# A change to a kernel

A Trainium2 kernel in raw Bass. Each change is traced through the code before it is run; then its result is given, and at the end why.

## The inputs

The reference program's inputs, by name, type and shape:

~~~text
x: float32 [32, 56, 128]
ctx_1024: float32 [32, 1500, 128]
mask_BxSxS2_bk1: bool [32, 56, 1500]
g_xattn: float32 [2]
g_ffn: float32 [2]
L0_xattn_Wq: float32 [128, 128]
L0_xattn_Wk: float32 [128, 128]
L0_xattn_Wv: float32 [128, 128]
L0_xattn_Wp: float32 [128, 128]
L0_xattn_bp: float32 [128]
L0_xattn_lq1: float32 [4]
L0_xattn_lk1: float32 [4]
L0_xattn_lq2: float32 [4]
L0_xattn_lk2: float32 [4]
L0_xattn_subln_w: float32 [8]
L0_ffn_router_w: float32 [8, 128]
L0_ffn_router_b: float32 [8]
L0_ffn_w_up: float32 [8, 256, 128]
L0_ffn_w_down: float32 [8, 128, 256]
L0_ffn_shared_w_up: float32 [1, 256, 128]
L0_ffn_shared_w_down: float32 [1, 128, 256]
L1_xattn_Wq: float32 [128, 128]
L1_xattn_bq: float32 [128]
L1_xattn_Wk: float32 [128, 128]
L1_xattn_bk: float32 [128]
L1_xattn_Wv: float32 [128, 128]
L1_xattn_bv: float32 [128]
L1_xattn_Wo: float32 [128, 128]
L1_xattn_bo: float32 [128]
L1_ffn_w12: float32 [8, 512, 128]
L1_ffn_w3: float32 [8, 128, 256]
L1_ffn_gate_w: float32 [8, 128]
~~~

## The kernel

This version passes the check below. Parts that the changes do not touch are left out, as marked.

~~~python
import math
from contextlib import ExitStack
import numpy as np
import concourse.bass as bass
from concourse import mybir
F32 = mybir.dt.float32
F16 = mybir.dt.float16
U8 = mybir.dt.uint8
ALU = mybir.AluOpType
ACT = mybir.ActivationFunctionType
AX = mybir.AxisListType
B, SQ, D, SK = 32, 56, 128, 1500
TOKENS = B * SQ
TT = 2 * SQ
NTT = TOKENS // TT
CH = 4
NCH = NTT // CH
CW = CH * TT
VH, VD = 16, 8
KT = 125
NKT = SK // KT
THIRD = 4
NTHIRD = NKT // THIRD
TK = THIRD * KT
NE = 8
FF = 256
EPS = 1e-5
LAMBDA_INIT = 0.8 - 0.6 * math.exp(-0.3 * 4)
QK_UP = 64.0
EXP_SCALE = 1.0 / (QK_UP * QK_UP)
BIG = 32768.0
SLOTS = 3
HALF = 64
PAIRS = 4
KROWS = 48
PIECE = 112
class Layer:
    def __init__(self, name, heads, hd, masked):
        self.name = name
        self.heads, self.hd = heads, hd
# ... lines 41 to 43 left out
        self.masked = masked
# ... lines 45 to 48 left out
        self.pieces = self.tiles * NTHIRD
# ... lines 50 to 53 left out
WIDE = {"ident": 128, **{f"W{w}T{i}": D for i in range(2) for w in "qkvp"}, "routerT0": NE, "routerT1": NE,
        "headsel0": L0.group_heads, "headsel1": L1.group_heads}
ROWS = {"gates": 4, "lambdas": 16, "bp0": D, "bp1": D, "bq1": D, "bv1": D, "router_b": NE, "desc": NE}
def unpacked(buffer, widths):
    parts, start = {}, 0
    for name, width in widths.items():
        parts[name] = buffer[:, start:start + width]
        start += width
    return parts
def halves_first(ap):
    return ap.rearrange("p (h r x) -> p r h x", h=2, r=2)
def at_least(eng, sem, value):
    if isinstance(value, int) and value <= 0:
        return
    eng.wait_ge(sem, value)
def build(nc, a, out):
    ctx = ExitStack()
    with ctx:
        def sb(name, shape, dt=F32):
            return ctx.enter_context(nc.sbuf_tensor(name, shape, dt))
        def sem(name):
            return ctx.enter_context(nc.semaphore(name))
        score_ps = [ctx.enter_context(nc.psum_tensor(f"score_ps{i}", [128, 2, 512], F32)) for i in range(2)]
        max_ps = [ctx.enter_context(nc.psum_tensor(f"max_ps{i}", [128, 512], F32)) for i in range(2)]
        acc_ps = ctx.enter_context(nc.psum_tensor("acc_ps", [128, 512], F32))
        spare_ps = ctx.enter_context(nc.psum_tensor("spare_ps", [128, 512], F32))
        bank = [score_ps[0][:, 0, :], score_ps[0][:, 1, :], score_ps[1][:, 0, :], score_ps[1][:, 1, :],
                max_ps[0][:, :], max_ps[1][:, :], acc_ps[:, :], spare_ps[:, :]]
        X = sb("X", [TT, NTT, D])
# ... lines 83 to 91 left out
        lam = small["lambdas"]
        ident = small["ident"]
        ks_words = 2 * PAIRS * SK
        kstack = [sb(f"kstack{i}", [128, ks_words], F16) for i in range(SLOTS)]
        qstack = [sb(f"qstack{i}", [128, L0.cols], F16) for i in range(SLOTS)]
        vext = [sb(f"vext{i}", [KT, NKT, VH // 2, 32]) for i in range(SLOTS)]
        probs = [sb(f"probs{i}", [KT, 2 * 896]) for i in range(2)]
        ctx_in = sb("ctx_in", [KT, NKT, D])
        ctxT = sb("ctxT", [128, 2, SK], F16)
        w_parts = sb("w_parts", [128, 2, 2, 2, D], F16)
        khl = sb("khl", [128, 2, SK], F16)
        qh = sb("qh", [128, TOKENS], F16)
        ql = sb("ql", [128, TOKENS], F16)
        qrows = sb("qrows", [128, PAIRS, SQ], F16)
        mask_in = sb("mask_in", [128, SK], U8)
        out_sb = sb("out_sb", [128, L0.o_cols])
        max_part = sb("max_part", [128, 16, NTHIRD])
        neg_max = sb("neg_max", [128, 16])
        max_rows = sb("max_rows", [16, 2, 128], F16)
        turned = sb("turned", [SQ, 2, 512])
        rden = sb("rden", [SQ, 2, 4, 4])
        heads_out = sb("heads_out", [SQ, 2, VH, VD])
        attn = sb("attn", [SQ, VH, VD])
        attn_sq = sb("attn_sq", [SQ, VH, VD])
        rms = sb("rms", [SQ, 2, VH])
        attn_n = sb("attn_n", [SQ, VH, VD])
        s_in = sem("inputs_loaded")
        s_set = sem("vector_setup")
        s_tanh = sem("tanh_done")
        loads = [(X[:, :, :], a["x"].rearrange("(t p) d -> p t d", p=TT)), (rows[:, :], a["rows"].partition_broadcast(128)),
                 (columns[:, :], a["columns"]), (wide[:, :], a["wide"])]
        lam_s = sb("lam_s", [128, 8])
        lam_t = sb("lam_t", [128, 8])
        with nc.Block() as block:
            @block.sync
            def _(sp):
                for dst, src in loads:
                    sp.dma_start(dst, src).then_inc(s_in, 16)
            @block.gpsimd
            def _(pool):
                for i in range(SLOTS):
                    nc.gpsimd.memset(vext[i][:, :, :, :], 0.0).then_inc(s_set, 1)
                pool.wait_ge(s_set, SLOTS)
                for i in range(SLOTS):
                    for h in range(2):
                        nc.gpsimd.memset(vext[i][:, :, :, 16 * h + VD:16 * h + VD + 1], 1.0)
                nc.gpsimd.memset(neg_half[:, :], -0.5)
                nc.gpsimd.memset(qrows[:, :, :], 0.0)
                nc.gpsimd.memset(mask_in[:, :], 0)
            @block.vector
            def _(dve):
# ... lines 143 to 145 left out
                link(nc.vector.tensor_tensor(lam_t[:, 4:8], lam[:, 8:12], lam[:, 12:16], ALU.mult))
                nc.vector.reduce_sum(lam_s[:, 0:2], lam_t[:, :].rearrange("p (a b) -> p a b", a=2), AX.X).then_inc(s_tanh, 1)
                dve.wait_ge(s_tanh, 3)
                link(nc.vector.tensor_tensor(lam_s[:, 4:5], lam_s[:, 3:4], lam_s[:, 2:3], ALU.subtract))
                link(nc.vector.tensor_scalar(lam_s[:, 5:6], lam_s[:, 4:5], -LAMBDA_INIT, None, ALU.add))
                link(nc.vector.tensor_scalar(small["WpT0"][:, :], small["WpT0"][:, :], small["subln"][:, :],
                                             1.0 - LAMBDA_INIT, ALU.mult, ALU.mult))
                for i in range(2):
                    link(nc.vector.tensor_scalar(small[f"WpT{i}"][:, :], small[f"WpT{i}"][:, :], tg[:, i:i + 1], None, ALU.mult))
                    link(nc.vector.tensor_scalar(small[f"bp{i}"][:, :], small[f"bp{i}"][:, :], tg[:, i:i + 1], None, ALU.mult))
                    for w in range(2):
                        weight = small[f"W{'kv'[w]}T{i}"][:, :]
                        high, low = w_parts[:, i, w, 0, :], w_parts[:, i, w, 1, :]
                        link(nc.vector.tensor_scalar(weight, weight, QK_UP, None, ALU.mult))
                        if i == 0 and w == 0:
                            weight = halves_first(weight)
                            high, low = (x.rearrange("p (r h x) -> p r h x", r=2, h=2) for x in (high, low))
                        link(nc.vector.tensor_copy(high, weight))
                        link(nc.vector.tensor_tensor(low, weight, high, ALU.subtract))
                link(nc.vector.tensor_scalar(small["bk1"][:, :], small["bk1"][:, :], QK_UP, None, ALU.mult))
            @block.scalar
            def _(act):
                act.wait_ge(s_tanh, 1)
                nc.scalar.activation(lam_s[:, 2:4], lam_s[:, 0:2], ACT.Exp).then_inc(s_tanh, 1)
                nc.scalar.activation(tg[:, :], tg[:, :], ACT.Tanh).then_inc(s_tanh, 1)
        q_dram = nc.dram_tensor("q_parts", (2, D, TOKENS), F16).ap()
        k_dram = nc.dram_tensor("k_parts", (B, 2, D, SK), F16).ap()
        ctx_dram = nc.dram_tensor("context_parts", (B, D, 2, SK), F16).ap()
        T = dict(nc=nc, a=a, q_dram=q_dram, k_dram=k_dram, ctx_dram=ctx_dram, sem=sem, bank=bank, score_ps=score_ps, max_ps=max_ps, acc_ps=acc_ps, spare_ps=spare_ps,
                 X=X, XnT=XnT, attnT=attnT, ident=ident, neg_half=neg_half, tg=tg, small=small, kstack=kstack,
                 qstack=qstack, vext=vext, probs=probs, ctx_in=ctx_in, ctxT=ctxT, w_parts=w_parts, khl=khl, qh=qh, ql=ql,
                 qrows=qrows, mask_in=mask_in, out_sb=out_sb, max_part=max_part,
                 neg_max=neg_max, max_rows=max_rows, turned=turned, rden=rden, heads_out=heads_out, attn=attn, attn_sq=attn_sq,
                 rms=rms, attn_n=attn_n, neg_lam=lam_s[0:SQ, 5:6], keep=keep, sb=sb, ctx=ctx)
        for L in (L0, L1):
            for kind in ("context", "mask"):
                T[f"{L.name}_{kind}_loaded"] = sem(f"{L.name}_{kind}_loaded")
        normalise(T, "norm0", 0)
        attend(T, L0)
        normalise(T, "norm0f", None, projected=0)
        feed_forward(T, 0)
        normalise(T, "norm1", 1)
        attend(T, L1)
        normalise(T, "norm1f", None, projected=1)
        feed_forward(T, 1)
        s_out = sem("result_stored")
        with nc.Block() as block:
            @block.sync
            def _(sp):
                sp.dma_start(out.rearrange("(t p) d -> p t d", p=TT), X[:, :, :]).then_inc(s_out, 16)
                sp.wait_ge(s_out, 16)
def apart(eng):
    eng.nop(nofuse=True)
def chain(eng, s):
    count = [0]
    def link(instruction):
        count[0] += 1
        instruction.then_inc(s, 1)
        eng.wait_ge(s, count[0])
    return link
def carve(words, start, shape):
    n = int(np.prod(shape))
    flat = words[:, 2 * start:2 * (start + n)].bitcast(F32)
    if len(shape) == 1:
        return flat
    if len(shape) == 2:
        return flat.rearrange("p (a b) -> p a b", a=shape[0])
    return flat.rearrange("p (a b c) -> p a b c", a=shape[0], b=shape[1])
def load_context(sp, T, L, n):
    loaded = T[L.name + "_context_loaded"]
    if L.masked:
        sp.dma_start(T["ctxT"][:, :, :], T["ctx_dram"][bass.ds(n, 1), :, :, :].rearrange("b d a k -> (b d) a k")).then_inc(loaded, 16)
    else:
        sp.dma_start(T["ctx_in"][:, :, :],
                     T["a"]["ctx"][bass.ds(n, 1), :, :].rearrange("b (t p) d -> (b p) t d", p=KT)).then_inc(loaded, 16)
def load_mask(sp, T, L, n):
    for r in range(2):
        sp.dma_start(T["mask_in"][HALF * r:HALF * r + SQ, :],
                     T["a"]["mask"][bass.ds(n * SQ, SQ), :]).then_inc(T[L.name + "_mask_loaded"], 16)
def normalise(T, tag, layer, projected=None):
    nc, a, sem, bank = T["nc"], T["a"], T["sem"], T["bank"]
    X, XnT, ident, small = T["X"], T["XnT"], T["ident"], T["small"]
    xn = carve(T["kstack"][1][0:TT, :], 0, [NTT, D])
    xsq = [carve(T["kstack"][2][0:TT, :], CH * D * i, [CH, D]) for i in range(2)]
    st = carve(T["kstack"][2][0:TT, :], 2 * CH * D, [6, NTT])
    keep = T["keep"]
    if projected is not None:
        s_po = sem(tag + "_output_projected")
    s_cent = sem(tag + "_centred")
    s_sq = sem(tag + "_squared")
    s_sum2 = sem(tag + "_squares_summed")
    s_var = sem(tag + "_variance_ready")
    s_rstd = sem(tag + "_rstd_ready")
    s_xn = sem(tag + "_normalised")
    s_xt = sem(tag + "_transposed")
    s_xnt = sem(tag + "_xnt_ready")
    if layer is not None:
        s_qn = sem(tag + "_queries_projected")
        s_qs = sem(tag + "_queries_scaled")
# ... lines 245 to 249 left out
    with nc.Block() as block:
# ... lines 251 to 253 left out
            def _(sp):
                up, down = expert_weights(T, projected)
                sp.dma_start(up, a[f"wup{projected}"]).then_inc(s_w, 16)
                sp.dma_start(down, a[f"wdn{projected}"]).then_inc(s_w, 16)
        if layer is not None:
            @block.sync
            def _(sp):
                load_context(sp, T, (L0, L1)[layer], 0)
                if layer == 1:
                    load_mask(sp, T, L1, 0)
                sp.wait_ge(s_qh, NCH)
                sp.dma_start(T["q_dram"][0, :, :], T["qh"][:, :]).then_inc(s_qd, 16)
                sp.wait_ge(s_ql, NCH)
                sp.dma_start(T["q_dram"][1, :, :], T["ql"][:, :]).then_inc(s_qd, 16)
        @block.vector
        def _(dve):
            link = chain(dve, sem(tag + "_chain"))
            def wide(v):
                return v.unsqueeze(2).to_broadcast([TT, CH, D])
            def centre(c):
                x = X[:, CH * c:CH * c + CH, :]
                s = [st[:, k, CH * c:CH * c + CH] for k in range(2)]
                if projected is not None:
                    dve.wait_ge(s_po, c + 1)
                    link(nc.vector.tensor_tensor(x, bank[4 + c][0:TT, :].rearrange("p (t d) -> p t d", t=CH), x, ALU.add))
                link(nc.vector.reduce_sum(s[0], x, AX.X))
                link(nc.vector.tensor_scalar(s[1], s[0], 1.0 / D, None, ALU.mult))
                nc.vector.tensor_tensor(xn[:, CH * c:CH * c + CH, :], x, wide(s[1]), ALU.subtract).then_inc(s_cent, 1)
            def variance(c):
                s = [st[:, k, CH * c:CH * c + CH] for k in range(6)]
                dve.wait_ge(s_sq, c + 1)
                nc.vector.reduce_sum(s[2], xsq[c % 2][:, :, :], AX.X).then_inc(s_sum2, 1)
                dve.wait_ge(s_sum2, c + 1)
                nc.vector.tensor_scalar(s[3], s[2], 1.0 / D, EPS, ALU.mult, ALU.add).then_inc(s_var, 1)
            centre(0)
            for c in range(1, NCH):
# ... lines 290 to 294 left out
            if layer == 1:
                for c in range(NCH):
# ... lines 297 to 300 left out
                    link(nc.vector.tensor_tensor(dst, ps, bq, ALU.add))
                    nc.vector.tensor_tensor(dst, dst, wide(keep[:, CH * c:CH * c + CH]), ALU.mult).then_inc(s_qs, 1)
            for c in range(NCH):
                dve.wait_ge(s_qh, c + 1)
                nc.vector.tensor_tensor(T["ql"][:, CW * c:CW * c + CW], bank[c][:, 0:CW],
                                        T["qh"][:, CW * c:CW * c + CW], ALU.subtract).then_inc(s_ql, 1)
        @block.gpsimd
        def _(pool):
            for c in range(NCH):
                pool.wait_ge(s_var, c + 1)
                nc.gpsimd.tensor_tensor(st[:, 4, CH * c:CH * c + CH], st[:, 3, CH * c:CH * c + CH],
                                        T["neg_half"][0:TT, 0:CH], ALU.pow).then_inc(s_rstd, 1)
                pool.wait_ge(s_rstd, c + 1)
                xm = xn[:, CH * c:CH * c + CH, :]
                nc.gpsimd.tensor_tensor(xm, xm, st[:, 4, CH * c:CH * c + CH].unsqueeze(2).to_broadcast([TT, CH, D]),
                                        ALU.mult).then_inc(s_xn, 1)
            if layer is not None:
                bias = small[f"bp{layer}"][0:TT, :].unsqueeze(1).to_broadcast([TT, CH, D])
                for c in range(NCH):
                    x = X[:, CH * c:CH * c + CH, :]
                    pool.wait_ge(s_cent, c + 1)
                    nc.gpsimd.tensor_tensor(x, x, bias, ALU.add)
        @block.tensor
# ... lines 324 to 351 left out
        def _(act):
# ... lines 353 to 357 left out
            for c in range(NCH):
                act.wait_ge(s_xt, c + 1)
                nc.scalar.activation(XnT[:, CW * c:CW * c + CW], bank[c][:, 0:CW], ACT.Copy).then_inc(s_xnt, 1)
            if layer is None:
                return
            if layer == 0:
# ... lines 364 to 367 left out
            for c in range(NCH):
                act.wait_ge(s_qt, c + 1)
                nc.scalar.activation(T["qh"][:, CW * c:CW * c + CW], bank[c][:, 0:CW], ACT.Copy).then_inc(s_qh, 1)
def attend(T, L):
    nc, a, sem, ident, small = T["nc"], T["a"], T["sem"], T["ident"], T["small"]
    score_ps, max_ps, acc_ps, spare_ps = T["score_ps"], T["max_ps"], T["acc_ps"], T["spare_ps"]
    probs, ctx_in, ctxT, khl, vext = T["probs"], T["ctx_in"], T["ctxT"], T["khl"], T["vext"]
    qrows, mask_in, out_sb = T["qrows"], T["mask_in"], T["out_sb"]
    max_part, neg_max, max_rows = T["max_part"], T["neg_max"], T["max_rows"]
    turned, rden, heads_out, attn, attn_sq, rms, attn_n = (T[k] for k in ("turned", "rden", "heads_out", "attn", "attn_sq", "rms", "attn_n"))
    layer = 0 if L is L0 else 1
    GD, GC, H = L.group_dims, L.group_cols, L.halves
    K_WORDS = PAIRS * SK
    kstack = [T["kstack"][i][:, 0:K_WORDS].rearrange("p (c k) -> p c k", c=PAIRS) for i in range(SLOTS)]
    mask_f = [T["kstack"][i][:, K_WORDS:K_WORDS + SK] for i in range(SLOTS)]
    big_eye = T["kstack"][0][:, K_WORDS + SK:K_WORDS + SK + 448]
    qstack = [T["qstack"][i][:, 0:PAIRS * GC].rearrange("p (c q) -> p c q", c=PAIRS) for i in range(SLOTS)]
    Wk, Wv = ([T["w_parts"][:, layer, w, part, :] for part in range(2)] for w in range(2))
    S = L.heads // VH
    s_const = sem(L.name + "_constant_rows")
    s_ctx, s_mask = T[L.name + "_context_loaded"], T[L.name + "_mask_loaded"]
    s_ks = [sem(f"{L.name}_kstack_filled{i}") for i in range(SLOTS)]
    s_qr = sem(L.name + "_query_rows_loaded")
    s_kd = [sem(f"{L.name}_key_part_stored{i}") for i in range(2)]
    if L.masked:
        s_big = sem(L.name + "_mask_converted")
    else:
        s_cst = sem(L.name + "_context_parts_stored")
        s_ctxT = sem(L.name + "_ctxT_high_ready")
        s_cl = sem(L.name + "_ctxT_low_ready")
    s_mrow = [sem(f"{L.name}_maximum_rows_filled{i}") for i in range(SLOTS)]
    s_kh = sem(L.name + "_key_high_ready")
    s_kl = sem(L.name + "_key_low_ready")
    s_v = sem(L.name + "_values_ready")
    s_qs = sem(L.name + "_qstack_ready")
    s_ready = sem(L.name + "_spare_filled")
    s_turned = sem(L.name + "_turned_output_ready")
    s_rden = sem(L.name + "_reciprocals_ready")
    s_at = sem(L.name + "_attnT_ready")
    s_scores = sem(L.name + "_scores_ready")
    s_exp = sem(L.name + "_probs_ready")
    s_av = sem(L.name + "_weighted_values_done")
    s_piece = sem(L.name + "_max_scores_ready")
    s_red = sem(L.name + "_max_reduced")
    s_neg = sem(L.name + "_negative_max_ready")
    s_mr = sem(L.name + "_max_split")
    s_os = sem(L.name + "_output_copied")
    s_attn = sem(L.name + "_attention_normalised")
    CONST = 16 * (2 * SLOTS + (2 if L.masked else 0))
    K_INC = 16 * 6
    Q_INC = 16 * 6
    M_INC = 16 * 4 * L.parts
    LAST = NKT - 1
# ... lines 421 to 432 left out
    AHEAD = 5
# ... lines 434 to 441 left out
    LEAD = {"T": 3, "K": 3, "V": 2, "M": 1, "F": -1, "A": -1}
    def at_step(n, t, side):
        return [(kind, n + LEAD[kind], i) for (kind, i), place in where.items()
                if place == (t, side) and 0 <= n + LEAD[kind] < B]
    def searched(n, t, k):
        if 2 * k >= per_step:
            return []
        d, place = (1, early + t * per_step) if t < NKT - AHEAD else (2, (t - NKT + AHEAD) * per_step)
        return [("P", n + d, place + 2 * k + r) for r in range(2)] if n + d < B else []
# ... lines 451 to 457 left out
    spare_count = {user: k for k, user in enumerate(first_preps + [user for user in order if user[0] != "P"])}
    def room(user):
        if user in place_of:
            return rooms[place_of[user] % len(rooms)]
        return first_banks[first_preps.index(user) % len(first_banks)]
    def drained(user):
        kind, n, i = user
        if kind == "T":
            return s_cl, NTHIRD * n + i + 1
        if kind == "K":
            return s_kl, NTHIRD * n + i + 1
        return {"V": (s_v, NTHIRD * n + i + 1), "M": (s_mr, n + 1), "P": (s_red, n * L.pieces + i + 1),
                "F": (s_turned, n * L.uses_f + i + 1), "A": (s_at, n + 1)}[kind]
    def piece(p):
        r, third, c, i = p % 2, p // 2 % NTHIRD, p // (2 * NTHIRD) % PAIRS, p // (2 * NTHIRD * PAIRS)
        return r, third, c, i, (i * 2 + r) * PAIRS + c
    with nc.Block() as block:
        @block.sync
        def _(sp):
            def constant_rows():
                for i in range(SLOTS):
                    for r in range(2):
                        row = HALF * r + KROWS
                        sp.dma_start(kstack[i][row:row + 2, :, :],
                                     a["ones_rows"].unsqueeze(1).to_broadcast([2, PAIRS, SK])).then_inc(s_const, 16)
                if L.masked:
                    for r in range(2):
                        sp.dma_start(big_eye[HALF * r:HALF * r + SQ, :].rearrange("q (c x) -> q c x", c=PAIRS),
                                     a["big_ident"].unsqueeze(1).to_broadcast([SQ, PAIRS, PIECE])).then_inc(s_const, 16)
            def load_q(n):
                if n == 0:
                    sp.wait_ge(T[f"queries_stored{layer}"], 32)
                at_least(sp, s_qs, n)
                for r in range(2):
                    for k, part in enumerate((0, 1, 0)):
                        row = HALF * r + GD * k
                        sp.dma_start(qrows[row:row + GD, :, :],
                                     T["q_dram"][part, HALF * r:HALF * r + HALF, n * SQ:n * SQ + SQ]
                                     .rearrange("(c d) q -> d c q", c=PAIRS)).then_inc(s_qr, 16)
            def store_context(n):
                sp.wait_ge(s_cl, NTHIRD * (n + 1))
                sp.dma_start(T["ctx_dram"][n:n + 1, :, :, :].rearrange("b d a k -> (b d) a k"),
                             ctxT[:, :, :]).then_inc(s_cst, 16)
            def store_k(n):
                for part in range(2):
                    sp.wait_ge((s_kh, s_kl)[part], NTHIRD * (n + 1))
                    sp.dma_start(T["k_dram"][n:n + 1, part, :, :].rearrange("b d k -> (b d) k"),
                                 khl[:, part, :]).then_inc(s_kd[part], 16)
            def fill_k(n):
                at_least(sp, s_scores, (n - 2) * NKT * H)
                for part, blocks in ((0, (0, 1)), (1, (2,))):
                    sp.wait_ge(s_kd[part], 16 * (n + 1))
                    for k in blocks:
                        for r in range(2):
                            row = HALF * r + GD * k
                            sp.dma_start(kstack[n % SLOTS][row:row + GD, :, :],
                                         T["k_dram"][n:n + 1, part, HALF * r:HALF * r + HALF, :]
                                         .rearrange("b (c d) k -> (b d) c k", c=PAIRS)).then_inc(s_ks[n % SLOTS], 16)
            def fill_m(n):
                sp.wait_ge(s_mr, n + 1)
                for part in range(2):
                    for r in range(2):
                        row = HALF * r + KROWS + part
                        for i in range(L.parts):
                            u = (i * 2 + r) * PAIRS
                            sp.dma_start(qstack[n % SLOTS][row:row + 1, :, PIECE * i:PIECE * (i + 1)],
                                         max_rows[u:u + PAIRS, part, 0:PIECE]).then_inc(s_mrow[n % SLOTS], 16)
            def next_context(n):
                if n >= B:
                    return
                if L.masked:
                    sp.wait_ge(s_v, NTHIRD * n)
                load_context(sp, T, L, n)
            def next_mask(n):
                if L.masked:
                    sp.wait_ge(s_big, n)
                    load_mask(sp, T, L, n)
            def prologue():
                load_q(0)
                constant_rows()
                for n in range(3):
                    if not L.masked:
                        store_context(n)
                    if n < 2 or not L.masked:
                        next_context(n + 1)
                    store_k(n)
                    if n < 2:
                        fill_k(n)
                        load_q(n + 1)
                        next_mask(n + 1)
                fill_m(0)
            prologue()
            for n in range(B):
                if n + 2 < B:
                    fill_k(n + 2)
                if n + 3 < B:
                    load_q(n + 3)
                    next_mask(n + 3)
                    if L.masked:
                        next_context(n + 3)
                if n + 1 < B:
                    fill_m(n + 1)
                if n + 3 < B:
                    if not L.masked:
                        store_context(n + 3)
                        next_context(n + 4)
# ... lines 564 to 566 left out
        LINKS = 2 * S + (8 if L is L0 else 0)
        def turned_view(x, h):
            return turned[:, :, 0:256 * S].rearrange("q i (s a j e) -> q i s a j e", s=S, a=2, j=4)[:, :, x, h, :, :]
        @block.gpsimd
        def _(pool):
            sel = small[f"headsel{layer}"]
            rows = HALF + KROWS
            def prepare(n):
                at_least(pool, s_scores, (n - 2) * NKT * H)
                pool.wait_ge(s_qr, Q_INC * (n + 1))
                nc.gpsimd.tensor_tensor(
                    qstack[n % SLOTS][0:rows, :, :].rearrange("r c (h q) -> r c h q", q=SQ),
                    qrows[0:rows, :, :].unsqueeze(2).to_broadcast([rows, PAIRS, L.group_heads, SQ]),
                    sel[0:rows, :].unsqueeze(1).unsqueeze(3).to_broadcast([rows, PAIRS, L.group_heads, SQ]), ALU.mult).then_inc(s_qs, 1)
                if L.masked:
                    pool.wait_ge(s_mask, 32 * (n + 1))
                    nc.gpsimd.tensor_scalar(mask_f[n % SLOTS][0:HALF + SQ, :], mask_in[0:HALF + SQ, :], -BIG, None, ALU.mult).then_inc(s_big, 1)
            def finish(n):
                count = [0]
                def link(instruction):
                    count[0] += 1
                    instruction.then_inc(s_chain, 1)
                    pool.wait_ge(s_chain, (n - 1) * LINKS + count[0])
                pool.wait_ge(s_rden, n * 2)
                for h in range(2):
                    for x in range(S):
                        ins = nc.gpsimd.tensor_tensor(
                            heads_out[:, x, :, :].rearrange("q (i j a) d -> q i j a d", i=2, a=2)[:, :, :, h, :],
                            turned_view(x, h)[:, :, :, 16 * h:16 * h + VD],
                            rden[:, h, 0:2 * S, :].rearrange("q (i s) j -> q i s j", i=2)[:, :, x, :].unsqueeze(3).to_broadcast([SQ, 2, 4, VD]),
                            ALU.mult)
                        link(ins)
                if L is L0:
                    link(nc.gpsimd.tensor_scalar(attn[:, :, :], heads_out[:, 1, :, :], T["neg_lam"], None, ALU.mult))
                    link(nc.gpsimd.tensor_tensor(attn[:, :, :], attn[:, :, :], heads_out[:, 0, :, :], ALU.add))
                    link(nc.gpsimd.tensor_tensor(attn_sq[:, :, :], attn[:, :, :], attn[:, :, :], ALU.mult))
                    for w in (4, 2, 1):
                        link(nc.gpsimd.tensor_tensor(attn_sq[:, :, 0:w], attn_sq[:, :, 0:w], attn_sq[:, :, w:2 * w], ALU.add))
                    link(nc.gpsimd.tensor_scalar(rms[:, 0, :], attn_sq[:, :, 0], 1.0 / VD, EPS, ALU.mult, ALU.add))
                    link(nc.gpsimd.tensor_tensor(rms[:, 1, :], rms[:, 0, :], T["neg_half"][0:SQ, 0:VH], ALU.pow))
                    nc.gpsimd.tensor_tensor(attn_n[:, :, :], attn[:, :, :], rms[:, 1, :].unsqueeze(2).to_broadcast([SQ, VH, VD]),
                                            ALU.mult).then_inc(s_attn, 1)
                else:
                    nc.gpsimd.tensor_tensor(attn_n[:, :, :].rearrange("q h d -> q (h d)"),
                                            heads_out[:, 0, :, :].rearrange("q h d -> q (h d)"),
                                            small["bv1"][0:SQ, :], ALU.add).then_inc(s_attn, 1)
            prepare(0)
            prepare(1)
# ... lines 615 to 621 left out
        def _(pe):
            def wait_for_room(user):
                k = place_of[user]
                if k >= len(rooms):
                    pe.wait_ge(*drained(order[k - len(rooms)]))
            def use(user):
# ... lines 628 to 637 left out
                if kind == "K":
# ... lines 639 to 642 left out
                    for k, (w, x) in enumerate(((0, 0), (1, 0), (0, 1))):
                        last = nc.tensor.matmul(spare_ps[:, 0:TK], Wk[w], ctxT[:, x, TK * i:TK * i + TK], start=k == 0, stop=k == 2)
                    last.then_inc(s_ready, 1)
                if kind == "V":
                    for t in range(THIRD):
                        c = TK * i + KT * t
                        for k, (x, w) in enumerate(((0, 0), (0, 1), (1, 0))):
                            last = nc.tensor.matmul(spare_ps[0:KT, D * t:D * t + D], ctxT[:, x, c:c + KT], Wv[w],
                                                    start=k == 0, stop=k == 2)
                    last.then_inc(s_ready, 1)
                if kind == "M":
                    pe.wait_ge(s_neg, n + 1)
                    nc.tensor.transpose(spare_ps[0:L.tiles, 0:PIECE], neg_max[0:PIECE, 0:L.tiles], ident[0:PIECE, 0:PIECE]).then_inc(s_ready, 1)
                if kind == "F":
                    pe.wait_ge(s_os, n + 1)
                    for b in range(2 * S):
                        k = (i * 2 * S + b) * SQ
                        last = nc.tensor.transpose(spare_ps[0:SQ, 128 * b:128 * b + 128], out_sb[:, k:k + SQ], ident[:, :])
                    last.then_inc(s_ready, 1)
                if kind == "A":
                    pe.wait_ge(s_attn, n + 1)
                    nc.tensor.transpose(spare_ps[:, 0:SQ], attn_n[:, :, :].rearrange("q h d -> q (h d)"), ident[0:SQ, 0:SQ]).then_inc(s_ready, 1)
            def search(pair):
                for _, n, p in pair:
                    if p == 0:
                        pe.wait_ge(s_ks[n % SLOTS], K_INC * (n // SLOTS + 1))
                        pe.wait_ge(s_qs, n + 1)
                        if L.masked:
                            pe.wait_ge(s_big, n + 1)
                    r, third, c, i, _ = piece(p)
                    if L.masked:
                        wait_for_room(("P", n, p))
                        nc.tensor.matmul(room(("P", n, p))[0:PIECE, 0:TK], big_eye[HALF * r:HALF * r + SQ, 0:PIECE],
                                         mask_f[n % SLOTS][HALF * r:HALF * r + SQ, TK * third:TK * third + TK],
                                         start=True, stop=False, skip_group_check=True)
                for _, n, p in pair:
                    r, third, c, i, _ = piece(p)
                    rows = slice(HALF * r, HALF * r + KROWS)
                    if not L.masked:
                        wait_for_room(("P", n, p))
                    nc.tensor.matmul(room(("P", n, p))[0:PIECE, 0:TK], qstack[n % SLOTS][rows, c, PIECE * i:PIECE * (i + 1)],
                                     kstack[n % SLOTS][rows, c, TK * third:TK * third + TK],
                                     start=not L.masked, stop=True, skip_group_check=True).then_inc(s_piece, 1)
            def scores(n, t, h):
                number = (n * NKT + t) * H + h
                at_least(pe, s_exp, number - 1)
                if t == 0 and h == 0:
                    pe.wait_ge(s_mrow[n % SLOTS], M_INC * (n // SLOTS + 1))
                buf = score_ps[(t * H + h) % 2]
                keys = slice(KT * t, KT * t + KT)
                if L.masked:
                    for r in range(2):
                        nc.tensor.matmul(buf[0:KT, r, 0:448], mask_f[n % SLOTS][HALF * r:HALF * r + SQ, keys],
                                         big_eye[HALF * r:HALF * r + SQ, :], start=True, stop=False, skip_group_check=True)
                here = PAIRS // H
                for k in range(here):
                    for r in range(2):
                        rows = slice(HALF * r, HALF * r + KROWS + 2)
                        last = nc.tensor.matmul(buf[0:KT, r, GC * k:GC * (k + 1)], kstack[n % SLOTS][rows, h * here + k, keys],
                                                qstack[n % SLOTS][rows, h * here + k, :], start=not L.masked, stop=True,
                                                skip_group_check=True)
                last.then_inc(s_scores, 1)
            def weigh(n, t, i):
                if i == 0:
                    pe.wait_ge(s_exp, (n * NKT + t + 1) * H)
                    if t == 0:
                        at_least(pe, s_os, n)
                        pe.wait_ge(s_v, NTHIRD * (n + 1))
                for j in range(4):
                    u = 4 * i + j
                    moving = probs[t % 2][:, 0:S * 896].rearrange("k (s c) -> k s c", s=S)[:, :, TT * u:TT * u + TT]
                    last = nc.tensor.matmul(
                        acc_ps[32 * j:32 * j + 32, TT * S * i:TT * S * (i + 1)].rearrange("p (s c) -> p s c", s=S),
                        vext[n % SLOTS][:, t, u, :], moving, start=(t == 0 and i == 0), stop=(t == LAST),
                        skip_group_check=True)
                if i == 1:
# ... lines 719 to 753 left out
        def _(act):
            def drain(user):
# ... lines 756 to 760 left out
                if kind == "T":
                    if i == 0:
                        at_least(act, s_cst, 16 * n)
                    nc.scalar.activation(ctxT[:, 0, TK * i:TK * i + TK], spare_ps[:, 0:TK], ACT.Copy).then_inc(s_ctxT, 1)
                if kind == "K":
                    if i == 0:
                        at_least(act, s_kd[0], 16 * n)
                    if L is L0:
                        nc.scalar.activation(khl[:, 0, TK * i:TK * i + TK], spare_ps[:, 0:TK], ACT.Copy).then_inc(s_kh, 1)
                    else:
                        nc.scalar.activation(khl[:, 0, TK * i:TK * i + TK], spare_ps[:, 0:TK], ACT.Identity,
# ... lines 772 to 783 left out
            def exps(n, t, h):
                number = (n * NKT + t) * H + h
                act.wait_ge(s_scores, number + 1)
                if h == 0:
                    at_least(act, s_av, n * NKT + t - 1)
                nc.scalar.activation(probs[t % 2][:, 896 * h:896 * h + 896].rearrange("k (b c) -> k b c", b=2),
                                     score_ps[(t * H + h) % 2][0:KT, :, 0:448], ACT.Exp, scale=EXP_SCALE).then_inc(s_exp, 1)
            def copy_output(n):
                act.wait_ge(s_av, n * NKT)
                nc.scalar.activation(out_sb[:, 0:L.o_cols], acc_ps[:, 0:L.o_cols], ACT.Copy).then_inc(s_os, 1)
            for user in first_preps:
                drain(user)
# ... lines 796 to 807 left out
        def _(dve):
            def drain(user):
# ... lines 810 to 814 left out
                if kind == "T":
                    k = slice(TK * i, TK * i + TK)
                    dve.wait_ge(s_ctxT, NTHIRD * n + i + 1)
                    nc.vector.tensor_tensor(ctxT[:, 1, k], spare_ps[:, 0:TK], ctxT[:, 0, k], ALU.subtract).then_inc(s_cl, 1)
                if kind == "K":
                    dve.wait_ge(s_kh, NTHIRD * n + i + 1)
                    if i == 0:
                        at_least(dve, s_kd[1], 16 * n)
                    if L is L0:
                        nc.vector.tensor_tensor(khl[:, 1, TK * i:TK * i + TK], spare_ps[:, 0:TK],
                                                khl[:, 0, TK * i:TK * i + TK], ALU.subtract).then_inc(s_kl, 1)
                    else:
                        nc.vector.scalar_tensor_tensor(khl[:, 1, TK * i:TK * i + TK], spare_ps[:, 0:TK], small["bk1"][:, :],
                                                       khl[:, 0, TK * i:TK * i + TK], ALU.add, ALU.subtract).then_inc(s_kl, 1)
                if kind == "M":
                    high, low = max_rows[0:L.tiles, 0, 0:PIECE], max_rows[0:L.tiles, 1, 0:PIECE]
                    nc.vector.tensor_scalar(high, spare_ps[0:L.tiles, 0:PIECE], 1.0 / BIG, None, ALU.mult).then_inc(s_high, 1)
                    dve.wait_ge(s_high, n + 1)
                    nc.vector.scalar_tensor_tensor(low, high, -BIG, spare_ps[0:L.tiles, 0:PIECE],
                                                   ALU.mult, ALU.add).then_inc(s_mr, 1)
            def reciprocals(n):
                dve.wait_ge(s_turned, n * L.uses_f)
                for h in range(2):
                    t5 = turned[:, :, 0:256 * S].rearrange("q i (s a j e) -> q i s a j e", s=S, a=2, j=4)
                    nc.vector.reciprocal(rden[:, h, 0:2 * S, :].rearrange("q (i s) j -> q i s j", i=2),
                                         t5[:, :, :, h, :, 16 * h + VD]).then_inc(s_rden, 1)
            def reduce_piece(user):
                _, n, p = user
                r, third, c, i, u = piece(p)
                if p == 0:
                    at_least(dve, s_neg, n)
                dve.wait_ge(s_piece, n * L.pieces + p + 1)
                nc.vector.reduce_max(max_part[0:PIECE, u, third:third + 1], room(user)[0:PIECE, 0:TK], AX.X).then_inc(s_red, 1)
                if p == L.pieces - 1:
                    dve.wait_ge(s_red, (n + 1) * L.pieces)
                    nc.vector.tensor_reduce(neg_max[0:PIECE, 0:L.tiles], max_part[0:PIECE, 0:L.tiles, :], AX.X, ALU.max,
                                            negate=True).then_inc(s_neg, 1)
            for user in first_preps:
                drain(user)
            for p in range(L.pieces):
                reduce_piece(("P", 0, p))
            drain(("M", 0, 0))
            for p in range(early):
                reduce_piece(("P", 1, p))
            for n in range(B):
                for t in range(NKT):
                    for user in searched(n, t, 0):
                        reduce_piece(user)
# ... lines 863 to 871 left out
def expert_weights(T, layer):
    NX = NE + 1 if layer == 0 else NE
    up = carve(T["kstack"][0][:, :], 0, [NX, FF * (1 + layer)])
    down = carve(T["kstack"][1][:, :], NTT * D, [NX, FF // 128, D])
    return up, down
def feed_forward(T, layer):
    nc, a, sem, bank, X, XnT, small = T["nc"], T["a"], T["sem"], T["bank"], T["X"], T["XnT"], T["small"]
    NX = NE + 1 if layer == 0 else NE
    UP = FF * (1 if layer == 0 else 2)
    NF = FF // 128
    gated = layer == 1
    UB = 2 if gated else 3
    DB = 2 if gated else 3
    HS = 4 if gated else 6
# ... lines 886 to 907 left out
    AHEAD = 2
    def makes_parts(c, e):
        if not isinstance(c, int):
            return [], []
        return [e + AHEAD] if e + AHEAD < NX else [], [e] if 1 <= e < NCH else []
# ... lines 913 to 916 left out
    row = T["probs"][1][0:TT, :]
# ... lines 918 to 921 left out
        s_mask = sem(n + "mask_loaded")
# ... lines 923 to 926 left out
    with nc.Block() as block:
        if layer == 0:
            @block.sync
            def _(sp):
                src = a["mask"].rearrange("(t p) k -> p t k", p=TT)
                for c in range(NCH):
                    if c:
                        sp.wait_ge(s_all, c * CH)
                    for t in range(CH):
                        sp.dma_start(mask_row[t], src[:, CH * c + t, :]).then_inc(s_mask, 16)
        def before_hidden(c, u):
            return c * NX + (u - HS) // NF + 1
        def steps(eng, body):
            body(0)
            with eng.Fori(1, NCH) as c:
                body(c)
# ... lines 943 to 949 left out
            def project(ps, c, e, row):
                for k, (w, x) in enumerate(((0, 0), (1, 0), (0, 1))):
                    last = nc.tensor.matmul(ps[:, 0:CW], wup_parts[e][w][:, row:row + 128], x_parts[x][:, bass.ds(c * CW, CW)],
                                            start=k == 0, stop=k == 2)
                return last
# ... lines 955 to 970 left out
            def down(c, e):
                number = c * NX + e
                pe.wait_ge(s_hid, (number + 1) * NF)
                at_least(pe, s_tmp, number - DB + 1)
                for t in range(CH):
                    for f in range(NF):
                        last = nc.tensor.matmul(bank[4 + e % DB - (0 if gated else 1)][0:TT, D * t:D * t + D],
                                                hidden[(e * NF + f) % HS][:, TT * t:TT * t + TT], wdn[:, e, f, :],
                                                start=f == 0, stop=f == NF - 1)
                last.then_inc(s_dn, 1)
            def chunk(c):
                for e in range(NX):
                    up(c, e)
                    if e:
                        down(c, e - 1)
                down(c, NX - 1)
# ... lines 987 to 989 left out
            def token_high(c):
                nc.scalar.activation(x_parts[0][:, CW * c:CW * c + CW], XnT[:, CW * c:CW * c + CW], ACT.Copy).then_inc(s_xh, 1)
            def weight_high(e):
                nc.scalar.activation(wup_parts[e][0], wup[:, e, :], ACT.Copy, scale=QK_UP).then_inc(s_wh, 1)
# ... lines 994 to 1017 left out
        def _(dve):
            link = chain(dve, sem(n + "chain"))
            def over(v):
                return v.unsqueeze(2).to_broadcast([TT, NTT, NE])
            def token_low(c):
                k = slice(CW * c, CW * c + CW)
                dve.wait_ge(s_xh, c + 1)
                nc.vector.tensor_tensor(x_parts[1][:, k], XnT[:, k], x_parts[0][:, k], ALU.subtract).then_inc(s_xl, 1)
            def weight_low(e):
                dve.wait_ge(s_wh, e + 1)
                nc.vector.scalar_tensor_tensor(wup_parts[e][1], wup[:, e, :], QK_UP, wup_parts[e][0],
                                               ALU.mult, ALU.subtract).then_inc(s_wl, 1)
            token_low(0)
            for e in range(AHEAD):
# ... lines 1032 to 1058 left out
            def take(c, e):
                number = c * NX + e
                dve.wait_ge(s_dn, number + 1)
                w = comb[:, bass.ds(c * CH, CH), e:e + 1].to_broadcast([TT, CH, D])
                at_least(dve, s_acc, number - DB + 1)
                nc.vector.tensor_tensor(tmp[e % DB][:, :, :],
                                        bank[4 + e % DB - (0 if gated else 1)][0:TT, :].rearrange("p (t d) -> p t d", t=CH),
                                        w, ALU.mult).then_inc(s_tmp, 1)
            def all_masked(c, t):
                if t == 0:
                    dve.wait_ge(s_mask, 16 * CH * (c + 1))
                nc.vector.tensor_reduce(keep[:, bass.ds(CH * c + t, 1)], mask_row[t], AX.X, ALU.min).then_inc(s_all, 1)
            def chunk(c):
                for e in range(NX):
# ... lines 1073 to 1079 left out
                    if gated:
                        for f in range(NF):
# ... lines 1082 to 1086 left out
                            nc.vector.scalar_tensor_tensor(hidden[u % HS][:, :], bank[2 * (u % UB) + 1][:, 0:CW], 1.0 / QK_UP,
                                                           gate[u % 2][:, :], ALU.mult, ALU.mult).then_inc(s_hid, 1)
                    if e:
                        take(c, e - 1)
# ... lines 1091 to 1100 left out
        @block.gpsimd
        def _(pool):
            nc.gpsimd.memset(total[:, :, :], 0.0).then_inc(s_zero, 1)
            pool.wait_ge(s_zero, 1)
            def chunk(c):
                for e in range(NX):
                    number = c * NX + e
                    pool.wait_ge(s_tmp, number + 1)
                    at_least(pool, s_acc, number)
                    apart(pool)
                    k = total[:, bass.ds(c * CH, CH), :]
                    nc.gpsimd.tensor_tensor(k, k, tmp[e % DB][:, :, :], ALU.add).then_inc(s_acc, 1)
            steps(pool, chunk)
def kernel(**inputs):
# ... lines 1115 to 1117 left out
    arrays = {
# ... lines 1119 to 1124 left out
        "big_ident": np.tile(np.eye(SQ) * BIG, L1.group_heads).astype(np.float16),
# ... lines 1126 to 1135 left out
    for i, L in enumerate((L0, L1)):
# ... lines 1137 to 1140 left out
    arrays["columns"] = np.stack([np.tile(x["L0_xattn_subln_w"], VH), x["L1_xattn_bk"]], axis=1)
    nc = bacc.Bacc("TRN2", target_bir_lowering=False, num_devices=1)
    feeds, aps = {}, {}
    for name, array in arrays.items():
        array = np.ascontiguousarray(array)
        feeds[f"in_{name}"] = array
        aps[name] = nc.dram_tensor(f"in_{name}", array.shape, mybir.dt.from_np(array.dtype), kind="ExternalInput").ap()
    out = nc.dram_tensor("result", (TOKENS, D), F32, kind="ExternalOutput").ap()
# ... lines 1149 to 1152 left out
~~~

## The check

Each version is built for the chip and then run in the instruction-level simulator with its race detector on. The run must end, and the outputs must be finite and agree with the reference within bounds. A version can fail by a data race, a semaphore race, a deadlock, NaN or inf, wrong values, a read of memory that it has not written, or a refusal by the build. The simulator fills memory that was never written with NaN and refuses most reads of bytes that still belong to an earlier tile.

## Change 1, to the kernel above

~~~diff
--- before.py
+++ after.py
@@ -6,6 +6,7 @@
 F32 = mybir.dt.float32
 F16 = mybir.dt.float16
 U8 = mybir.dt.uint8
+BF16 = mybir.dt.bfloat16
 ALU = mybir.AluOpType
 ACT = mybir.ActivationFunctionType
 AX = mybir.AxisListType
@@ -104,6 +105,7 @@
         ql = sb("ql", [128, TOKENS], F16)
         qrows = sb("qrows", [128, PAIRS, SQ], F16)
         mask_in = sb("mask_in", [128, SK], U8)
+        mask_in2 = sb("mask_in2", [PIECE, SK], U8)
         out_sb = sb("out_sb", [128, L0.o_cols])
         max_part = sb("max_part", [128, 16, NTHIRD])
         neg_max = sb("neg_max", [128, 16])
@@ -174,7 +176,7 @@
         T = dict(nc=nc, a=a, q_dram=q_dram, k_dram=k_dram, ctx_dram=ctx_dram, sem=sem, bank=bank, score_ps=score_ps, max_ps=max_ps, acc_ps=acc_ps, spare_ps=spare_ps,
                  X=X, XnT=XnT, attnT=attnT, ident=ident, neg_half=neg_half, tg=tg, small=small, kstack=kstack,
                  qstack=qstack, vext=vext, probs=probs, ctx_in=ctx_in, ctxT=ctxT, w_parts=w_parts, khl=khl, qh=qh, ql=ql,
-                 qrows=qrows, mask_in=mask_in, out_sb=out_sb, max_part=max_part,
+                 qrows=qrows, mask_in=mask_in, mask_in2=mask_in2, out_sb=out_sb, max_part=max_part,
                  neg_max=neg_max, max_rows=max_rows, turned=turned, rden=rden, heads_out=heads_out, attn=attn, attn_sq=attn_sq,
                  rms=rms, attn_n=attn_n, neg_lam=lam_s[0:SQ, 5:6], keep=keep, sb=sb, ctx=ctx)
         for L in (L0, L1):
@@ -221,6 +223,8 @@
 def load_mask(sp, T, L, n):
     for r in range(2):
         sp.dma_start(T["mask_in"][HALF * r:HALF * r + SQ, :],
+                     T["a"]["mask"][bass.ds(n * SQ, SQ), :]).then_inc(T[L.name + "_mask_loaded"], 16)
+        sp.dma_start(T["mask_in2"][SQ * r:SQ * r + SQ, :],
                      T["a"]["mask"][bass.ds(n * SQ, SQ), :]).then_inc(T[L.name + "_mask_loaded"], 16)
 def normalise(T, tag, layer, projected=None):
     nc, a, sem, bank = T["nc"], T["a"], T["sem"], T["bank"]
@@ -380,6 +384,8 @@
     K_WORDS = PAIRS * SK
     kstack = [T["kstack"][i][:, 0:K_WORDS].rearrange("p (c k) -> p c k", c=PAIRS) for i in range(SLOTS)]
     mask_f = [T["kstack"][i][:, K_WORDS:K_WORDS + SK] for i in range(SLOTS)]
+    mask_add = [T["kstack"][i][0:PIECE, K_WORDS + SK + 448:K_WORDS + 2 * SK + 448].bitcast(BF16) for i in range(SLOTS)]
+    masked_scores = [T["kstack"][i][0:PIECE, K_WORDS + 2 * SK + 448:K_WORDS + 2 * SK + 448 + 2 * TK].bitcast(F32) for i in range(2)]
     big_eye = T["kstack"][0][:, K_WORDS + SK:K_WORDS + SK + 448]
     qstack = [T["qstack"][i][:, 0:PAIRS * GC].rearrange("p (c q) -> p c q", c=PAIRS) for i in range(SLOTS)]
     Wk, Wv = ([T["w_parts"][:, layer, w, part, :] for part in range(2)] for w in range(2))
@@ -391,6 +397,7 @@
     s_kd = [sem(f"{L.name}_key_part_stored{i}") for i in range(2)]
     if L.masked:
         s_big = sem(L.name + "_mask_converted")
+        s_add = sem(L.name + "_additive_mask_ready")
     else:
         s_cst = sem(L.name + "_context_parts_stored")
         s_ctxT = sem(L.name + "_ctxT_high_ready")
@@ -530,7 +537,7 @@
                 load_context(sp, T, L, n)
             def next_mask(n):
                 if L.masked:
-                    sp.wait_ge(s_big, n)
+                    sp.wait_ge(s_add, n)
                     load_mask(sp, T, L, n)
             def prologue():
                 load_q(0)
@@ -579,8 +586,10 @@
                     qrows[0:rows, :, :].unsqueeze(2).to_broadcast([rows, PAIRS, L.group_heads, SQ]),
                     sel[0:rows, :].unsqueeze(1).unsqueeze(3).to_broadcast([rows, PAIRS, L.group_heads, SQ]), ALU.mult).then_inc(s_qs, 1)
                 if L.masked:
-                    pool.wait_ge(s_mask, 32 * (n + 1))
+                    pool.wait_ge(s_mask, 64 * (n + 1))
                     nc.gpsimd.tensor_scalar(mask_f[n % SLOTS][0:HALF + SQ, :], mask_in[0:HALF + SQ, :], -BIG, None, ALU.mult).then_inc(s_big, 1)
+                    pool.wait_ge(s_big, n + 1)
+                    nc.gpsimd.tensor_scalar(mask_add[n % SLOTS], T["mask_in2"][:, :], -BIG * BIG, None, ALU.mult).then_inc(s_add, 1)
             def finish(n):
                 count = [0]
                 def link(instruction):
@@ -667,27 +676,20 @@
                     if p == 0:
                         pe.wait_ge(s_ks[n % SLOTS], K_INC * (n // SLOTS + 1))
                         pe.wait_ge(s_qs, n + 1)
-                        if L.masked:
-                            pe.wait_ge(s_big, n + 1)
-                    r, third, c, i, _ = piece(p)
-                    if L.masked:
-                        wait_for_room(("P", n, p))
-                        nc.tensor.matmul(room(("P", n, p))[0:PIECE, 0:TK], big_eye[HALF * r:HALF * r + SQ, 0:PIECE],
-                                         mask_f[n % SLOTS][HALF * r:HALF * r + SQ, TK * third:TK * third + TK],
-                                         start=True, stop=False, skip_group_check=True)
                 for _, n, p in pair:
                     r, third, c, i, _ = piece(p)
                     rows = slice(HALF * r, HALF * r + KROWS)
-                    if not L.masked:
-                        wait_for_room(("P", n, p))
+                    wait_for_room(("P", n, p))
                     nc.tensor.matmul(room(("P", n, p))[0:PIECE, 0:TK], qstack[n % SLOTS][rows, c, PIECE * i:PIECE * (i + 1)],
                                      kstack[n % SLOTS][rows, c, TK * third:TK * third + TK],
-                                     start=not L.masked, stop=True, skip_group_check=True).then_inc(s_piece, 1)
+                                     start=True, stop=True, skip_group_check=True).then_inc(s_piece, 1)
             def scores(n, t, h):
                 number = (n * NKT + t) * H + h
                 at_least(pe, s_exp, number - 1)
                 if t == 0 and h == 0:
                     pe.wait_ge(s_mrow[n % SLOTS], M_INC * (n // SLOTS + 1))
+                    if L.masked:
+                        pe.wait_ge(s_big, n + 1)
                 buf = score_ps[(t * H + h) % 2]
                 keys = slice(KT * t, KT * t + KT)
                 if L.masked:
@@ -844,7 +846,15 @@
                 if p == 0:
                     at_least(dve, s_neg, n)
                 dve.wait_ge(s_piece, n * L.pieces + p + 1)
-                nc.vector.reduce_max(max_part[0:PIECE, u, third:third + 1], room(user)[0:PIECE, 0:TK], AX.X).then_inc(s_red, 1)
+                best, scores = max_part[0:PIECE, u, third:third + 1], room(user)[0:PIECE, 0:TK]
+                if L.masked:
+                    if p == 0:
+                        dve.wait_ge(s_add, n + 1)
+                    at_least(dve, s_red, n * L.pieces + p - 1)
+                    nc.vector.tensor_tensor_reduce(masked_scores[p % 2], scores, mask_add[n % SLOTS][:, TK * third:TK * third + TK],
+                                                   1.0, -3.0e38, ALU.add, ALU.max, best).then_inc(s_red, 1)
+                else:
+                    nc.vector.reduce_max(best, scores, AX.X).then_inc(s_red, 1)
                 if p == L.pieces - 1:
                     dve.wait_ge(s_red, (n + 1) * L.pieces)
                     nc.vector.tensor_reduce(neg_max[0:PIECE, 0:L.tiles], max_part[0:PIECE, 0:L.tiles, :], AX.X, ALU.max,
~~~

### Trace

**Step 1. The hunks in order.**
- `BF16` alias.
- `mask_in2`, SBUF [112, 1500] U8, added to `T`.
- `load_mask`: two more DMAs per sample into `mask_in2` rows 0:56 and 56:112, on the same semaphore.
- `attend`: views `mask_add` (three slots, bf16) and `masked_scores` (two, F32) inside `kstack`; new semaphore `s_add`.
- `next_mask` waits `s_add` instead of `s_big`.
- `prepare`: threshold 64 per sample, then a second Pool instruction writes `mask_add`.
- `search`: mask matmul and `s_big` wait removed, `start=True` everywhere. `scores`: `s_big` wait added.
- `reduce_piece`: for L1, `tensor_tensor_reduce` replaces `reduce_max`.

**Step 2. Shapes and the carved views.** `big_ident` is broadcast to [56, 4, 112], so L1 has two heads per group. A piece has rows h*56+q. With `pieces = tiles * NTHIRD`, and u = r*4+c for one part, L1 has 8 tiles and 24 pieces. A `kstack` row has 12000 halfwords. Keys take 0:6000, `mask_f` 6000:7500, `big_eye` 7500:7948, `mask_add` 7948:9448, `masked_scores` 9448:10448. No two overlap and all fit. The F32 view starts at byte 18896, a multiple of 4, and holds 500 values, equal to `TK`. The bf16 view starts on an even byte, as the Trainium skill's operand alignment rule asks.

**Step 3. Could an older tenant of those bytes interfere?** `xn`, `xsq`, `st` and the expert weights are carved from `kstack`, but in `normalise` and `feed_forward`, which have their own `nc.Block()`. The new views are written only by `prepare` and `reduce_piece` in `attend`. Key fills stay within words 0:6000, and `big_eye` ends at 7948. These bytes have no other user in L1's block.

**Step 4. First writes.** `mask_in2` has no memset, but its two DMAs cover rows 0:56 and 56:112, all 112 rows and all 1500 columns, so its full-tile read meets no unwritten byte. `mask_add` is read as [112, 500] at thirds 0, 1, 2, inside the [112, 1500] written. `masked_scores` is never read. `max_part[0:112, u, third]` gets its value from the accumulator output for every one of the 24 pieces before `neg_max` reads it.

**Step 5. Does 64 per sample fit?** Each `load_mask` issues four DMAs of 16. Sample 0 is loaded in `normalise`, where `layer == 1`, giving 64; `prepare(0)` waits 64*(0+1). Sample 1 is issued after `s_add >= 1`, which follows the 64 wait, so the count is exactly 64 before any new increment begins. At n = 31 the wait is 2048. A partial sum cannot meet a wait.

**Step 6. Overwriting the inputs.** `next_mask(n)` waits `s_add >= n`, the end of `prepare(n-1)`'s second instruction. Could `mask_in` still be read by the first? Pool executes `pool.wait_ge(s_big, n + 1)` between the two, so `s_add` also implies that the `mask_f` write has finished. Both inputs are free.

**Step 7. Overwriting `mask_add`.** `prepare(n)` reuses the slot of n-3. Take n = 3: Pool waits `s_scores` at 1*12*H, all scores of sample 0. The first of these waited `s_mrow`, filled after `s_mr`, which came after the M transpose's `pe.wait_ge(s_neg, n + 1)`; the `neg_max` instruction that raises `s_neg` came after `dve.wait_ge(s_red, (n + 1) * L.pieces)`. All 24 reads of sample 0's slot are therefore complete. For n = 0, 1, 2 the slots are fresh.

**Step 8. Readers of the masks.** DVE waits `s_add >= n+1` at p = 0; pieces follow in order, so the rest are covered. PE reads `mask_f` only in `scores` now, and the wait removed from `search` reappears there at t = 0, h = 0, before the mask matmul. `s_const` for `big_eye` is not waited for in the printed `search` or `scores`; its wait is in lines left out, and `search` of sample 0 precedes every `scores`, so neither hunk removes it.

**Step 9. `masked_scores[p % 2]`, write after write.** The wait is `s_red >= n*24 + p - 1`. At n = 0, p = 2 it is 1: piece 0 done. At n = 1, p = 0 it is 23: pieces 0 to 22 done, and slot 0's last writer was piece 22. At n = 1, p = 1 it is 24: piece 23 done. At n = 31, p = 23 it is 766: pieces up to (31, 21) done. Each previous writer of the slot has completed. `s_red` is raised once per piece in both branches. The first two values, -1 and 0, are skipped by `at_least`.

**Step 10. PE rooms.** Previously both rooms were awaited before the mask matmuls; now each is awaited before its own matmul, the order L0 already runs. Could that deadlock? A room last used by a piece is freed by that piece's `s_red`, and the reduction needs `s_add`, which depends on Pool's mask conversion, just as `s_piece` formerly depended on `s_big`. `prepare` gained only a wait on its own `s_big`. In the sync prologue `next_mask(1)` needs `prepare(0)`, whose inputs are `load_q(0)` and the mask already loaded; `next_mask(2)` needs `prepare(1)`. No new cycle is visible. The choice of rooms is left out, but the hunks do not change it.

**Step 11. PSUM accumulation.** The lone matmul has `start=True`, so stale contents cannot be added. DVE releases the bank through the `s_red` increment of the reduction.

**Step 12. Operand legality.** The reduction has one PSUM input, one SBUF bf16 input, and F32 SBUF outputs. The Trainium skill allows VectorE at most one tensor input from PSUM, so this fits, and the two-SBUF-input hang rule does not arise. Pool touches only SBUF. The argument order of `tensor_tensor_reduce` (scale, initial value, two ops, accumulator) is consistent with the operands given; its signature is not printed, so it remains an uncertainty.

**Step 13. Values.** The old path added 32768 * -32768 = -2^30; `-BIG * BIG` is -2^30, exact in bf16, as is 0. `mask_in2` repeats the 56 queries for the two heads, matching rows h*56+q. `-3.0e38` is within fp32 and below any masked score. `scores` still adds -2^30 through `big_eye`, so the maximum and the scores agree, rows with every key masked included.

**Step 14. Space.** `mask_in2` adds 1500 bytes per partition. The full total cannot be formed with allocations left out. One more semaphore is a small growth too.

**Step 15. Weighing.** No fault was found. The riskiest new access is the shared `masked_scores` scratch, closed by `at_least(dve, s_red, n * L.pieces + p - 1)`; next is `mask_add` reuse, closed by the `s_scores` wait through `s_neg`. The remaining risk is a build refusal over the new instruction or space. The forecast is a pass.

Verdict before the run: it passes the check (chance of passing: 80 in 100).

### Result

The version passed the check. It also gave the right result on a Trainium2 chip.

## Why change 1 passed

A near version failed with a data race:

~~~text
RaceCondition: Single-core race (core 0)
WRITE(kstack0) without proper synchronization with prior op WRITE(kstack0) which is DVE instruction #2091, but this WRITE is only synchronized with DVE instructions through #2090.
[cut]
~~~

From that version to this one:

~~~diff
--- before.py
+++ after.py
@@ -386,5 +386,5 @@
     mask_f = [T["kstack"][i][:, K_WORDS:K_WORDS + SK] for i in range(SLOTS)]
     mask_add = [T["kstack"][i][0:PIECE, K_WORDS + SK + 448:K_WORDS + 2 * SK + 448].bitcast(BF16) for i in range(SLOTS)]
-    masked_scores = T["kstack"][0][0:PIECE, K_WORDS + 2 * SK + 448:K_WORDS + 2 * SK + 448 + 2 * TK].bitcast(F32)
+    masked_scores = [T["kstack"][i][0:PIECE, K_WORDS + 2 * SK + 448:K_WORDS + 2 * SK + 448 + 2 * TK].bitcast(F32) for i in range(2)]
     big_eye = T["kstack"][0][:, K_WORDS + SK:K_WORDS + SK + 448]
     qstack = [T["qstack"][i][:, 0:PAIRS * GC].rearrange("p (c q) -> p c q", c=PAIRS) for i in range(SLOTS)]
@@ -851,5 +851,6 @@
                     if p == 0:
                         dve.wait_ge(s_add, n + 1)
-                    nc.vector.tensor_tensor_reduce(masked_scores, scores, mask_add[n % SLOTS][:, TK * third:TK * third + TK],
+                    at_least(dve, s_red, n * L.pieces + p - 1)
+                    nc.vector.tensor_tensor_reduce(masked_scores[p % 2], scores, mask_add[n % SLOTS][:, TK * third:TK * third + TK],
                                                    1.0, -3.0e38, ALU.add, ALU.max, best).then_inc(s_red, 1)
                 else:
~~~

The new L1 branch in `reduce_piece` gives each VectorE instruction a full scratch output that nobody reads. That output is the easiest place to break, because successive pieces write it back to back.

In the near version every piece wrote the one `masked_scores` in `kstack0`. The only per-piece wait was `dve.wait_ge(s_piece, n * L.pieces + p + 1)`, which follows PE and not the previous DVE write. The message fits this: a WRITE(kstack0) conflicts with the WRITE by DVE instruction #2091, yet is ordered only through #2090. The two are likely reductions of consecutive pieces.

The passing version alternates `masked_scores[p % 2]` and adds `at_least(dve, s_red, n * L.pieces + p - 1)`. Piece p then starts only when pieces through p-2 have raised `s_red`, and p-2 is the last writer of that slot. With 24 pieces per sample the parity carries over: at n=1, p=0 the wait is 23, so piece 22 is done; at p=1 it is 24, so piece 23 is done.

The deciding rule, from the message, is that two VectorE writes to the same bytes need a wait or an explicit drain between them that covers the first write; DVE queue order alone is not accepted. The near version on a chip: not run.

The trace in hindsight. The forecast was right. Step 9 decided it: it names the reuse of `masked_scores[p % 2]` and counts `s_red` at 1, 23, 24 and 766. Each agrees with the code: 766 is 31*24 + 22, so pieces through (31, 21) are done. Step 9 holds. Step 10 misstates the old order: before the change each room was awaited directly before its own mask matmul, so the first mask matmul came before the second room's wait, and both rooms were awaited only before the query-key matmuls. The slip does not change that step's conclusion.

Step 8's `s_const` wait and step 10's room choice rest on left-out lines, as does the Pool order after `prepare(1)`. Steps 12 and 14 left the `tensor_tensor_reduce` signature and the space total open; the passed check settles both. The chip run gave the right result too.

To carry over. When a fused reduction replaces a plain one on VectorE, treat its unread full-size output as a write: find the last writer of that slot and check that a semaphore wait covers its completion, across the sample boundary too.
